# A change to a kernel

A Trainium2 kernel in raw Bass. Each change is traced through the code before it is run; then its result is given, and at the end why.

## The inputs

From the reference program:

~~~python
kernel_name = 'mk_gnn_preln_d4_gnn_r16_9e0f8b'
~~~

The reference program's inputs, by name, type and shape:

~~~text
x: float32 [6250, 96]
src: int32 [100000]
dst: int32 [100000]
L0_gnn_qW: float32 [96, 96]
L0_gnn_kW: float32 [96, 96]
L0_gnn_vW: float32 [96, 96]
L1_gnn_W: float32 [96, 96]
L1_gnn_b: float32 [96]
L3_gnn_W1: float32 [96, 96]
L3_gnn_b1: float32 [96]
L3_gnn_W2: float32 [96, 96]
L3_gnn_b2: float32 [96]
~~~

## The kernel

This version passes the check below. Parts that the changes do not touch are left out, as marked.

~~~python
from contextlib import ExitStack
import concourse.bass as bass
from concourse import mybir
ALU = mybir.AluOpType
ACT = mybir.ActivationFunctionType
AX = mybir.AxisListType
F32, F16, BF16, F8 = mybir.dt.float32, mybir.dt.float16, mybir.dt.bfloat16, mybir.dt.float8e4
I32, U16, U8 = mybir.dt.int32, mybir.dt.uint16, mybir.dt.uint8
P = 128
NODES, EDGES, D, HEADS = 6250, 100000, 96, 4
DH = D // HEADS
TILES = -(-NODES // P)
LAST = NODES - (TILES - 1) * P
GROUP = 2 * P
GROUPS = -(-NODES // GROUP)
WIDE = GROUPS * GROUP
PAIRS = (TILES + 1) // 2
# ... lines 18 to 23 stand in the diff
SCAN = 125
COLS = EDGES // SCAN
STRIDE = 16
CHUNK = 5
CHUNKS = GROUPS // CHUNK
# ... lines 29 to 31 left out
EARLY = (CHUNKS - 1) * CHUNK
# ... lines 33 to 38 left out
BODIES = TILES // RING
# ... lines 40 to 48 left out
EPS_LN, EPS_ATT, EPS_MSG = 1e-5, 1e-8, 1e-7
STEPS, ALPHA, BETA = 10, 0.1, 0.9
THETA = BETA ** STEPS + ALPHA * sum(BETA ** i for i in range(STEPS))
class Sig:
    def __init__(self, k, name, start=0):
        self.sem = k.top.enter_context(k.nc.semaphore(name))
        self.base = start
# ... lines 56 to 58 left out
    def at(self, n):
        return self.base + n
class Again(Sig):
    def __init__(self, k, old, n):
        self.sem, self.base = old.sem, n
# ... lines 64 to 68 left out
    def at(self, X, e):
        return X * self.per + (e + 1 + self.base)
class Kernel:
    def __init__(self, nc, top):
        self.nc, self.top, self.sigs = nc, top, []
        self.v, self.a, self.pe, self.pool, self.sp = nc.vector, nc.scalar, nc.tensor, nc.gpsimd, nc.sync
    def sig(self, name, start=0):
        return Sig(self, name, start)
    def buf(self, ctx, name, shape, dt):
        return ctx.enter_context(self.nc.sbuf_tensor(name, shape, dt))
    def bank(self, ctx, name, dt=F32):
        return ctx.enter_context(self.nc.psum_tensor(name, [P, 2048 // mybir.dt.size(dt)], dt))
    def settle(self, eng):
        eng.sem_inc(self.spare.sem, 1)
def over(ap, n):
    return ap.unsqueeze(2).to_broadcast([ap.shape[0], ap.shape[1], n])
def under(ap, n):
    return ap.unsqueeze(1).to_broadcast([ap.shape[0], n, ap.shape[1]])
def flat(ap):
    return ap.rearrange("p a d -> p (a d)")
def tiles_of(b):
    return slice(b * RING, (b + 1) * RING)
def signals(k):
    k.spare = k.sig("spare")
# ... lines 93 to 101 stand in the diff
    k.bound_in = k.sig("bound_in")
    k.rows_t, k.rows_sb, k.kv_zero = (k.sig(x) for x in ("rows_t", "rows_sb", "kv_zero"))
    k.rows_out = [k.sig(f"rows_out{h}") for h in range(2)]
    k.prepared = k.sig("prepared")
# ... lines 106 to 111 stand in the diff
    k.most_s, k.most_ps, k.verdict = (k.sig(x) for x in ("most_s", "most_ps", "verdict"))
def constants_and_loads(k, x_in, dst_in, ws):
# ... lines 114 to 119 stand in the diff
        pool.iota(k.count1[:], [[1, P]], base=1, channel_multiplier=0,
                  allow_small_or_imprecise_dtypes=True).then_inc(k.const_raw.sem, 1)
        pool.wait_ge(k.const_raw.sem, k.const_raw.at(1))
        pool.affine_select(out=k.ident[:], in_=k.ident[:], compare_op=ALU.not_equal, fill=1.0, base=0,
                           pattern=[[-1, P]], channel_multiplier=1)
        pool.affine_select(out=k.tri[:], in_=k.ones[:], compare_op=ALU.is_gt, fill=0.0, base=0,
# ... lines 126 to 136 left out
    def scalar():
# ... lines 138 to 142 left out
        for b_, w, bias in zip(k.wl, (w1, w31, w32), (b1, b31, b32)):
            a.dma_start(b_[0:D, :], w).then_inc(k.params_in.sem, 16)
            a.dma_start(b_[D:D + 1, :], bias.rearrange("(a n) -> a n", a=1)).then_inc(k.params_in.sem, 16)
    gpsimd(), vector(), scalar(), sync()
def load_edges(k, src_in, dst_in):
    v, a, pe, pool, sp = k.v, k.a, k.pe, k.pool, k.sp
    with ExitStack() as ctx:
        below = k.buf(ctx, "below", [SCAN, GROUPS], F32)
# ... lines 151 to 166 stand in the diff
            some = k.dall[:].rearrange("p (e s) -> p e s", s=STRIDE)[:, :, 0]
            v.tensor_tensor(less[:], under(some, GROUPS), over(bound[:], COLS // STRIDE), ALU.is_lt).then_inc(k.below.sem, 1)
            v.wait_ge(k.below.sem, k.below.at(1))
            v.tensor_reduce(below[:], less[:], AX.X, ALU.add).then_inc(k.below.sem, 1)
            v.wait_ge(k.first_ps.sem, k.first_ps.at(1))
# ... lines 172 to 178 stand in the diff
                    norm.scale(turn - 2)
                if 1 <= turn <= NORMED:
                    norm.variance(turn - 1)
                if turn < NORMED:
                    norm.center(turn)
        def tensor():
            pe.wait_ge(k.consts.sem, k.consts.at(1))
# ... lines 186 to 192 stand in the diff
            for g in range(early):
                load(a, g, k.ed, dst_in)
            for turn in range(NORMED + 1):
                if turn >= 1:
                    norm.deviation(turn - 1)
                if turn < NORMED:
                    norm.square(turn)
                for g in range(early + a_turn * turn, min(early + a_turn * (turn + 1), GROUPS)):
                    load(a, g, k.ed, dst_in)
        def sync():
            sp.wait_ge(k.first.sem, k.first.at(2))
            for g in range(GROUPS):
# ... lines 205 to 216 stand in the diff
        self.mean, self.var, self.rstd = k.col
    def center(self, b):
        k, v, t = self.k, self.k.v, tiles_of(b)
        v.tensor_reduce(self.mean[:, t], k.X[:, t, :], AX.X, ALU.add).then_inc(k.ln_sum.sem, 1)
        v.wait_ge(k.ln_sum.sem, k.ln_sum.at(b + 1))
        v.tensor_scalar(self.mean[:, t], self.mean[:, t], 1.0 / D, None, ALU.mult).then_inc(k.ln_mean.sem, 1)
        v.wait_ge(k.ln_mean.sem, k.ln_mean.at(b + 1))
        v.tensor_tensor(k.H[:, t, :], k.X[:, t, :], over(self.mean[:, t], D), ALU.subtract).then_inc(k.ln_cen.sem, 1)
    def square(self, b):
        k, a, t = self.k, self.k.a, tiles_of(b)
        a.wait_ge(k.ln_cen.sem, k.ln_cen.at(b + 1))
        a.square(k.T[:, t, :], k.H[:, t, :]).then_inc(k.ln_sq.sem, 1)
    def variance(self, b):
# ... lines 230 to 241 stand in the diff
        v.reciprocal(self.rstd[:, t], self.rstd[:, t]).then_inc(k.ln_rstd.sem, 1)
        v.wait_ge(k.ln_rstd.sem, k.ln_rstd.at(b + 1))
        v.scalar_tensor_tensor(k.H[:, t, :], k.H[:, t, :], 0.0, over(self.rstd[:, t], D),
# ... lines 245 to 251 stand in the diff
    def __init__(self, k, spare):
        super().__init__(k)
        self.spare = spare
    def of(self, turn):
        b = NORMED + turn // self.STEPS
        return (b, turn % self.STEPS) if b < BODIES else (None, None)
    def columns(self, turn):
        k, v = self.k, self.k.v
        b, step = self.of(turn)
        if step == 1:
# ... lines 262 to 275 stand in the diff
        if step is None:
            return
        if step == 3:
            return self.deviation(b)
        tiles = range(RING * b, RING * b + RING)
        if step == 0:
            for t in tiles:
                x = a.activation(k.H[:, t, :], k.X[:, t, :], ACT.Copy, accum_out=self.mean[:, t:t + 1])
            x.then_inc(k.ln_sum.sem, 1)
        if step == 1:
            a.wait_ge(k.ln_mean.sem, k.ln_mean.at(b + 1))
            for t in tiles:
                x = a.activation(k.H[:, t, :], k.X[:, t, :], ACT.Identity, bias=self.mean[:, t:t + 1])
            x.then_inc(k.ln_cen.sem, 1)
        if step == 2:
# ... lines 291 to 297 stand in the diff
                x = a.activation(k.H[:, t, :], k.H[:, t, :], ACT.Relu, scale=self.rstd[:, t:t + 1])
# ... lines 299 to 305 stand in the diff
        for turn in range(BODIES + 2):
            if turn >= 2:
                norm.scale(turn - 2)
# ... lines 309 to 313 left out
        for turn in range(BODIES + 1):
# ... lines 315 to 320 left out
class Linear:
# ... lines 322 to 334 left out
    def copies(self, i):
# ... lines 336 to 338 left out
        for h, (j0, j1) in enumerate(((0, 4), (4, RING))):
            a.wait_ge(k.lin_tr.sem, k.lin_tr.at(2 * i + h + 1))
            a.activation(k.aT[i % 2][0:D, j0 * P:j1 * P], self.tr[h][0:D, 0:(j1 - j0) * P],
                         ACT.Copy).then_inc(k.lin_copied.sem, 1)
# ... lines 343 to 351 left out
    def outputs(self, i, eng):
        k = self.k
        for j in range(RING):
            t = RING * i + j
            eng.wait_ge(k.lin_mm.sem, k.lin_mm.at(t + 1))
# ... lines 357 to 386 left out
class Folded:
# ... lines 388 to 409 left out
    def copy(self, b, h):
# ... lines 411 to 415 left out
        a.activation(k.aT[h][0:D, 0:(j1 - j0) * P], self.place(b, h)[0:D, 0:(j1 - j0) * P], ACT.Copy).then_inc(k.lin_copied.sem, 1)
# ... lines 417 to 425 left out
    def output(self, b, h):
        k, n = self.k, 2 * b + h
        j0, j1 = self.PARTS[h]
        eng, finish = self.finish[b // BODIES]
        eng.wait_ge(k.lin_mm.sem, k.lin_mm.at(n + 1))
# ... lines 431 to 444 left out
class Projection:
# ... lines 446 to 455 left out
    def squares(self):
# ... lines 457 to 459 left out
        pe.matmul(self.turned[:, 0:3 * D], k.ones[0:D, :], self.w2[:], start=True, stop=True).then_inc(k.q_unit_ps.sem, 1)
    def roots(self):
# ... lines 462 to 468 left out
        a.sqrt(unit[:], unit[:]).then_inc(k.q_root.sem, 1)
    def units(self):
# ... lines 471 to 473 left out
        v.tensor_scalar(unit[:].bitcast(I32), unit[:].bitcast(I32), EXPONENT, None, ALU.bitwise_and).then_inc(k.q_unit.sem, 1)
# ... lines 475 to 490 left out
        pool.memset(k.kv[:, TILES:BTILES, :, :], 0.0).then_inc(k.kv_zero.sem, 1)
# ... lines 492 to 494 left out
    def transposes(self, g):
# ... lines 496 to 498 left out
        pe.wait_ge(k.ln_h.sem, k.ln_h.at(self.tiles(g)[-1] // RING + 1))
# ... lines 500 to 502 left out
    def copy(self, g):
# ... lines 504 to 507 left out
        a.activation(k.aT[g % 2][0:D, 0:n * P], self.turned[0:D, 0:n * P], ACT.Copy).then_inc(k.lin_copied.sem, 1)
# ... lines 509 to 521 left out
    def high(self, g):
        k, a = self.k, self.k.a
        a.wait_ge(k.lin_mm.sem, k.lin_mm.at(g + 1))
        a.wait_ge(k.x_plus.sem, k.x_plus.at(self.tiles(g)[-1] // RING + 1))
# ... lines 526 to 534 left out
    def end(self):
        k = self.k
        for e in (k.v, k.a, k.pe, k.pool, k.sp):
            e.wait_ge(k.q_lo.sem, k.q_lo.at(GROUPS))
            e.wait_ge(k.q_per.sem, k.q_per.at(5))
            e.wait_ge(k.kv_zero.sem, k.kv_zero.at(2))
# ... lines 541 to 548 left out
def bucket_edges(k, projection):
    v, a, pe, pool, sp = k.v, k.a, k.pe, k.pool, k.sp
    with ExitStack() as ctx:
# ... lines 552 to 554 left out
        base = k.buf(ctx, "base", [P, GROUPS], F32)
# ... lines 556 to 559 left out
        count0_2 = k.buf(ctx, "count0_2", [P, P, 2], BF16)
        bt = [k.buf(ctx, f"bt{i}", [P, TWOS_RUN, TILES, 2], BF16) for i in range(2)]
        vals = [k.buf(ctx, f"vals{i}", [P, TWOS_RUN, TILES, 2], BF16) for i in range(2)]
        prod = k.buf(ctx, "prodb", [P, TWOS_RUN, TILES, 2], BF16)
        prod2 = k.buf(ctx, "prod2", [P, TWOS_RUN, EVEN // 2, 2], BF16)
        half = TWOS_RUN // 2
        near = [k.buf(ctx, f"near{i}", [P, 2, half, RUN], BF16) for i in range(2)]
# ... lines 567 to 572 stand in the diff
        rows16 = [k.buf(ctx, f"rows16_{h}", [P, 2, BTILES, g1 - g0], F16) for h, (g0, g1) in enumerate(parts)]
        identh = k.buf(ctx, "identh", [P, P], F16)
        warm = k.buf(ctx, "warm", [P, 1], F32)
# ... lines 576 to 580 left out
        half_d, lower = (spare[:, (2 + i) * GROUPS * RUN:(3 + i) * GROUPS * RUN].bitcast(I32).rearrange(
            "p (g r) -> p g r", r=RUN) for i in range(2))
        pc = k.bank(ctx, "pc2")
        pt = [pc[:].bitcast(F16), projection.turned[:].bitcast(F16)]
        n_early = 2 * -(-BTILES // TURN[0])
# ... lines 586 to 592 stand in the diff
            return row.rearrange("p (a t) -> p a t", t=2).unsqueeze(2).to_broadcast([P, TWOS_RUN, n, 2])
        def of_group(t, g):
            return in_twos(t[:, g, :], TILES)
        def moved(g, row, first, n):
            of = tiles01[:, :, g, 0:RUN]
            return bass.AP(of.tensor, of.offset + 2 * row + first, [of.ap[0], of.ap[1], [2, half], [1, n]])
        def vector():
            projection.squares()
            v.tensor_scalar(count0_2[:], over(k.count1[:], 2), 1.0, None, ALU.subtract)
# ... lines 602 to 607 stand in the diff
            v.tensor_scalar(half_d, k.ed[:], P, 8, ALU.bitwise_and, ALU.logical_shift_left)
            projection.roots()
            v.wait_ge(k.prepared.sem, k.prepared.at(1))
            v.tensor_scalar(valid, rel, float(GROUP - 1), None, ALU.is_le).then_inc(k.prepared.sem, 1)
# ... lines 612 to 619 left out
            v.scalar_tensor_tensor(lower, lower, float(FIRST_D * P), k.es[:], ALU.add, ALU.add).then_inc(k.prepared.sem, 1)
            v.wait_ge(k.prepared.sem, k.prepared.at(7))
            v.tensor_copy(tile_odd[:, :, 0:2 * RUN - 1], tile0[:, :, 1:2 * RUN]).then_inc(k.prepared.sem, 1)
            v.wait_ge(k.prepared.sem, k.prepared.at(8))
# ... lines 624 to 641 stand in the diff
            v.tensor_reduce(k.filled[:], pc[0:1, 0:2], AX.X, ALU.add).then_inc(k.filled_s.sem, 1)
        def decode(h):
            of = slice(*parts[h])
            v.wait_ge(k.slots_out.sem, k.slots_out.at(parts[h][1]))
            bits = placed[:, :, of].bitcast(U16)
# ... lines 647 to 658 left out
        def planes(h):
            of = slice(*parts[h])
            bits = placed[:, :, of].bitcast(U16)
            v.wait_ge(k.decoded.sem, k.decoded.at(2 * h + 1))
            v.tensor_copy(k.slots[:, 0, :, of], rows16[h][:, 0, :, :]).then_inc(k.planes.sem, 1)
            v.tensor_scalar(k.slots[:, 2, :, of], second[:, :, of], 1.0, None, ALU.max).then_inc(k.planes.sem, 1)
            v.tensor_scalar(k.slots[:, 1, :, of], bits, 11, HIGH_D - 1, ALU.logical_shift_right,
                            ALU.bitwise_and).then_inc(k.planes.sem, 1)
            v.tensor_scalar(k.slots[:, 3, :, of], bits, 7, LOW_D - 1, ALU.logical_shift_right,
                            ALU.bitwise_and).then_inc(k.planes.sem, 1)
        def vector_count(g):
# ... lines 670 to 674 left out
            v.tensor_tensor(bt[i][:], number_2[:].unsqueeze(1).to_broadcast([P, TWOS_RUN, TILES, 2]), of_group(tile1, g),
                            ALU.is_equal).then_inc(k.bt.sem, 1)
            if g >= 2:
                v.wait_ge(k.ranked.sem, k.ranked.at(g - 1))
            for to, row, first, n in ((near[i], half, 0, RUN), (far[i], 0, TWOS_RUN, TWOS_RUN)):
                v.tensor_tensor(to[:], tile1[:, g, first:].unsqueeze(1).unsqueeze(1).to_broadcast([P, 2, half, n]),
                                moved(g, row, first, n), ALU.is_equal).then_inc(k.same.sem, 1)
            v.wait_ge(k.bt.sem, k.bt.at(g + 1))
            if g >= 2:
                v.wait_ge(k.placed.sem, k.placed.at(g - 1))
            v.tensor_tensor(vals[i][:], bt[i][:], of_group(code[:].bitcast(BF16), g), ALU.mult).then_inc(k.val.sem, 1)
        def vector_before(g):
# ... lines 687 to 690 left out
            v.tensor_tensor(prod[:], bt[g % 2][:], before[g % 2][:].unsqueeze(1).to_broadcast([P, TWOS_RUN, TILES, 2]),
# ... lines 692 to 694 left out
        def vector_place(g):
            v.wait_ge(k.rank.sem, k.rank.at(g + 1))
# ... lines 697 to 712 stand in the diff
                    tensor_rank(turn - 1)
                if turn < GROUPS:
# ... lines 715 to 727 left out
            pe.matmul(pc[0:1, 0:2], k.ones[:, 0:1], k.full[:], start=True, stop=True).then_inc(k.full_ps.sem, 1)
# ... lines 729 to 739 left out
        def copy_rows(h, n0, n1, m):
            first = h * n_early
            a.wait_ge(k.rows_t.sem, k.rows_t.at(first + n1))
            a.activation(flat(k.slot_rows[0:m, first + n0:first + n1, :]), pt[h][0:m, 0:(n1 - n0) * P],
                         ACT.Copy).then_inc(k.rows_sb.sem, 1)
# ... lines 745 to 764 left out
        def tensor_place(g):
            pe.wait_ge(k.val.sem, k.val.at(g + 1))
# ... lines 767 to 792 stand in the diff
                if turn < GROUPS:
                    projection.high(turn)
                i = turn - EARLY - 1
                if 0 <= 8 * i < n_early:
# ... lines 797 to 803 stand in the diff
            of = k.slot_rows[0:m, h * n_early + n0:h * n_early + n1, :].rearrange("p (x i) e -> p i x e", i=2)
            for i in range(2):
# ... lines 806 to 818 left out
        for e in (v, a, pe, pool, k.sp):
            e.wait_ge(k.rows_out[0].sem, k.rows_out[0].at(64))
            e.wait_ge(k.planes.sem, k.planes.at(8))
# ... lines 822 to 837 left out
def attention_and_adjacency(k, ctx):
# ... lines 839 to 860 left out
    pr = k.bank(ctx, "pr")
# ... lines 862 to 895 left out
    def sync_step(X, c, first=False, chunks=CP):
# ... lines 897 to 936 left out
    def factors(X, e):
# ... lines 938 to 946 left out
        v.tensor_tensor(high_d[b][:], highs[:].unsqueeze(1).to_broadcast(high), sixteen.to_broadcast(high),
                        ALU.is_equal).then_inc(k.high_d.sem, 1)
        v.tensor_tensor(low_d[b][:], lows[:].unsqueeze(1).to_broadcast(low), place.to_broadcast(low),
                        ALU.is_equal).then_inc(k.parts_d.sem, 1)
        v.wait_ge(k.high_d.sem, k.high_d.at(X, b))
        v.tensor_tensor(high_d[b][:], high_d[b][:], half.to_broadcast(high), ALU.mult).then_inc(k.parts_d.sem, 1)
    def one_hots(X, e):
# ... lines 954 to 958 left out
        v.tensor_tensor(hs[i][:], k.count1[:].rearrange("p (a t) -> p a t", t=2).unsqueeze(1).to_broadcast(row_of),
                        ss[b][:, 0, g, :].unsqueeze(2).to_broadcast(row_of), ALU.is_equal).then_inc(k.hot.sem, 1)
        v.wait_ge(k.parts_d.sem, k.parts_d.at(X, 2 * b + 1))
        both = [P, CHUNK, HIGH_D, LOW_D // 2, 2]
        v.tensor_tensor(hd[i][:], high_d[b][:, g, :, :].unsqueeze(3).to_broadcast(both),
                        low_d[b][:, g, :, :].unsqueeze(2).to_broadcast(both), ALU.mult).then_inc(k.hot_d.sem, 1)
# ... lines 965 to 967 left out
    def vector_step(X, c, first=False, chunks=CP):
# ... lines 969 to 1010 left out
    def gpsimd_step(X, c, first=False, chunks=CP):
# ... lines 1012 to 1065 left out
    def tensor_step(X, c, first=False, chunks=CP):
# ... lines 1067 to 1082 left out
    def exponent(X, e):
# ... lines 1084 to 1086 left out
        a.activation(wv[i][:, :, D:D + HEADS], sc[i][:].rearrange("p (g h) -> p g h", h=HEADS), ACT.Exp,
                     scale=k.score_unit[:]).then_inc(k.exped.sem, 1)
    def copy_q(X, b):
        a.wait_ge(k.queried.sem, k.queried.at(X, CHUNKS * (b + 1) - 1 - CP))
        a.activation(flat(q2[b][:]), k.q2[:, 2 * X + b, :], ACT.Copy).then_inc(k.q_in.sem, 1)
    def widen(X, e):
        a.wait_ge(k.hot.sem, k.hot.at(X, e))
        a.wait_ge(k.summed.sem, k.summed.at(X, e - HOMES))
        a.activation(flat(hs_wide[e % HOMES][:]), hs[e % 2][:].rearrange("p g a t -> p (g a t)"),
                     ACT.Copy).then_inc(k.wide.sem, 1)
    def copy_kv(X, e):
# ... lines 1098 to 1100 left out
        for n in range(3):
            count = min(2, CHUNK - 2 * n)
            a.wait_ge(k.taken.sem, k.taken.at(X, 3 * e + n))
            a.activation(flat(kv[i][:, 2 * n:2 * n + count, :]), pk[n][:, 0:count * 2 * D],
                         ACT.Copy).then_inc(k.kv_out.sem, 1)
    def copy_sums(X, e):
# ... lines 1107 to 1109 left out
        a.activation(sums[b][:], pr[:, 0:AV], ACT.Copy).then_inc(k.totalled.sem, 1)
    def scalar_step(X, c, first=False, chunks=CP):
# ... lines 1112 to 1124 left out
    def paired(eng, step, lag=LAG, meanwhile=None):
# ... lines 1126 to 1136 left out
    def vector():
# ... lines 1138 to 1147 left out
        v.tensor_scalar(k.filled[:], k.filled[:], float(EDGES), None, ALU.is_equal).then_inc(k.most_s.sem, 1)
# ... lines 1149 to 1172 left out
    def scalar():
        paired(a, scalar_step, meanwhile=lambda: norm.square(0))
        norm.deviation(0)
        a.wait_ge(k.ln_h.sem, k.ln_h.at(1))
        a.activation(k.T[:, tiles_of(0), :], k.H[:, tiles_of(0), :], ACT.Exp).then_inc(k.exps.sem, 1)
    norm = Norm(k)
# ... lines 1179 to 1205 left out
        k.sig(x) for x in ("u_set", "exps", "prods", "hi", "res", "lo", "hi2", "res2", "lo2"))
# ... lines 1207 to 1231 left out
    def loads(self, i, r0=0):
# ... lines 1233 to 1278 left out
def softmax_dense(k, ps, bank, Y, Ua):
    v, a, pe = k.v, k.a, k.pe
    with ExitStack() as ctx:
# ... lines 1282 to 1287 left out
        norm = Norm(k)
# ... lines 1289 to 1293 left out
        def vector():
# ... lines 1295 to 1310 left out
            for i in range(BODIES):
                v.wait_ge(k.agg.sem, k.agg.at(i))
                tiles = tiles_of(i)
                for h, (j0, j1) in enumerate(Folded.PARTS):
# ... lines 1315 to 1322 left out
                    den, num, eps, inverse = (x[:, j0:j1] for x in (dn[:, :, 0, :], dn[:, :, 1, :], e[:], inv[:]))
# ... lines 1324 to 1332 left out
                    v.tensor_tensor(num, num, eps, ALU.add).then_inc(k.msg.sem, 1)
# ... lines 1334 to 1362 left out
        def scalar():
            for b in range(BODIES):
                t = tiles_of(b)
                if b:
                    a.wait_ge(k.ln_h.sem, k.ln_h.at(b + 1))
                    a.activation(k.T[:, t, :], k.H[:, t, :], ACT.Exp).then_inc(k.exps.sem, 1)
                a.wait_ge(k.exps.sem, k.exps.at(b + 1))
                a.activation(U[:, t, 0:D], k.T[:, t, :], ACT.Copy).then_inc(k.hi.sem, 1)
# ... lines 1371 to 1373 left out
                a.activation(U[:, t, 2 * D:3 * D], Y[:, t, :], ACT.Copy).then_inc(k.hi2.sem, 1)
# ... lines 1375 to 1377 left out
                a.activation(U[:, t, 3 * D:4 * D], Y[:, t, :], ACT.Copy, scale=LO).then_inc(k.lo2.sem, 1)
# ... lines 1379 to 1383 left out
        def scalar_sums():
            for i in range(BODIES):
                for j in range(RING):
                    a.wait_ge(k.free.sem, k.free.at(RING * i + j + 1 - RING))
                    a.wait_ge(k.done.sem, k.done.at(RING * i + j + 1))
                    a.activation(lo[:, j, :, :], halves(ps[j])[:, :, 1, :], ACT.Copy, scale=1.0 / LO).then_inc(k.low.sem, 1)
                tiles = tiles_of(i)
                a.wait_ge(k.deg0.sem, k.deg0.at(i + 1))
                a.sqrt(k.rc[:, tiles], k.rc[:, tiles]).then_inc(k.deg_sqrt.sem, 1)
# ... lines 1393 to 1397 left out
                a.activation(Ua[:, tiles, 0:D], k.T[:, tiles, :], ACT.Copy).then_inc(k.hi.sem, 1)
                a.wait_ge(k.res.sem, k.res.at(i + 1))
                a.activation(Ua[:, tiles, D:2 * D], k.T[:, tiles, :], ACT.Copy, scale=LO).then_inc(k.u_ready.sem, RING)
# ... lines 1401 to 1434 left out
        scalar(), vector(), scalar_sums(), tensor(), blocks.sync(early=1), first_loads()
# ... lines 1436 to 1444 left out
def degree_columns(k, unit, rc_is_there=False):
    v, a = k.v, k.a
    columns = (k.g, k.dinv) if rc_is_there else (k.g, k.dinv, k.rc)
    def vector():
# ... lines 1449 to 1455 left out
        v.wait_ge(k.deg_rec.sem, k.deg_rec.at(len(columns)))
# ... lines 1457 to 1462 left out
    def scalar():
        for n, t in enumerate(columns):
            a.wait_ge(k.deg0.sem, k.deg0.at(n + 1))
            a.sqrt(t[:], t[:]).then_inc(k.deg_sqrt.sem, 1)
# ... lines 1467 to 1473 left out
def begin(k, b):
    v, t = k.v, tiles_of(b)
    v.wait_ge(k.ln_h.sem, k.ln_h.at(b + 1))
    v.scalar_tensor_tensor(k.T[:, t, :], k.H[:, t, :], SCALE, over(k.rc[:, t], D), ALU.mult, ALU.mult).then_inc(k.begun.sem, 1)
    v.wait_ge(k.begun.sem, k.begun.at(b + 1))
    v.tensor_scalar(k.H[:, t, :], k.T[:, t, :], ALPHA, None, ALU.mult).then_inc(k.part.sem, 1)
def end_appnp(k, b):
# ... lines 1481 to 1483 left out
    v.tensor_tensor(k.X[:, t, :], k.X[:, t, :], k.T[:, t, :], ALU.add).then_inc(k.ln_x.sem, 1)
    v.wait_ge(k.ln_x.sem, k.ln_x.at(b + 1))
class Unit:
# ... lines 1487 to 1494 left out
    def sums(self):
        k, pe = self.k, self.k.pe
        pe.wait_ge(k.w2_set.sem, k.w2_set.at(1))
        pe.matmul(self.bank[:, 0:D], k.ones[0:D + 1, :], self.w2[:], start=True, stop=True).then_inc(k.unit_ps.sem, 1)
# ... lines 1499 to 1502 left out
    def root(self):
        k, a = self.k, self.k.a
        a.wait_ge(k.unit.sem, k.unit.at(1))
        a.sqrt(self.unit[:], self.unit[:]).then_inc(k.unit_root.sem, 1)
    def power(self):
        k, v, unit = self.k, self.k.v, self.unit
        v.wait_ge(k.unit_root.sem, k.unit_root.at(1))
        v.tensor_scalar(unit[:].bitcast(I32), unit[:].bitcast(I32), EXPONENT, None, ALU.bitwise_and).then_inc(k.unit.sem, 1)
# ... lines 1511 to 1514 left out
def appnp_and_convolutions(k, ctx, ps, bank, Ua, out):
# ... lines 1516 to 1523 left out
    norm = Norm(k)
# ... lines 1525 to 1528 left out
            sp.wait_ge(k.done.sem, k.done.at(RING * n["at"] + r + 1 - RING))
            k.settle(sp)
            sp.dma_start(k.ring[r][:, 0:WIDE], k.t_d[RING * n["body"] + r, :, :]).then_inc(k.ring_in[r].sem, 16)
    def products(n):
        for r in range(RING):
            pe.wait_ge(k.free.sem, k.free.at(RING * n["at"] + r + 1 - RING))
            pe.wait_ge(k.ring_in[r].sem, k.ring_in[r].at(16 * n["at"] + 16))
            k.settle(pe)
            w = k.ring[r][:, 0:WIDE].bitcast(F8).rearrange("p (g e h) -> p g e h", e=P, h=2)
            for t in range(TILES):
                if r == 0 and t == TILES - RING:
                    pe.wait_ge(k.u_ready.sem, k.u_ready.at(TILES * n["step"] + TILES))
# ... lines 1541 to 1557 left out
    def copies(n):
        for j in range(RING):
# ... lines 1560 to 1563 left out
            a.activation(lo[:, j, :], ps[j][:, D:2 * D], ACT.Copy, scale=1.0 / LO).then_inc(k.low.sem, 1)
            a.wait_ge(k.uf.sem, k.uf.at(of))
            k.settle(a)
            a.activation(flat(n["next"][:, tile, 0:D]), uf[j][:], ACT.Copy).then_inc(k.u_hi.sem, 1)
            a.wait_ge(k.u_res.sem, k.u_res.at(of))
            k.settle(a)
            a.activation(flat(n["next"][:, tile, D:2 * D]), res[j][:], ACT.Copy, scale=LO).then_inc(k.u_ready.sem, 1)
    def numbers(eng):
        def bodies(step, U, Un, first=0):
            if eng is pe:
                pe.wait_ge(k.u_ready.sem, k.u_ready.at(TILES * step + TILES - RING))
# ... lines 1575 to 1577 left out
        yield from bodies(0, Ua, Ub, 1 if eng in (pe, sp) else 0)
# ... lines 1579 to 1589 left out
    def last_rows():
        for n in last_numbers():
            b = n["body"]
            t = tiles_of(b)
            for j in range(RING):
# ... lines 1595 to 1598 left out
                v.scalar_tensor_tensor(k.T[:, RING * b + j, :], z[:, j, :], k.g[:, RING * b + j:RING * b + j + 1],
                                       k.H[:, RING * b + j, :], ALU.mult, ALU.add).then_inc(k.uf.sem, 1)
            v.wait_ge(k.uf.sem, k.uf.at(RING * n["at"] + RING))
# ... lines 1602 to 1605 left out
            v.wait_ge(k.ln_h.sem, k.ln_h.at(b + 1))
# ... lines 1607 to 1616 left out
    def last_copies():
        for n in last_numbers():
            b = n["body"]
            t = tiles_of(b)
            for j in range(RING):
# ... lines 1622 to 1624 left out
                a.activation(lo[:, j, :], ps[j][:, D:2 * D], ACT.Copy, scale=1.0 / LO).then_inc(k.low.sem, 1)
# ... lines 1626 to 1628 left out
            a.activation(Ua[:, t, 0:D], UD[:, t, :], ACT.Copy).then_inc(k.hi.sem, 1)
            a.wait_ge(k.res.sem, k.res.at(b + 1))
            a.activation(Ua[:, t, D:2 * D], k.T[:, t, :], ACT.Copy, scale=LO).then_inc(k.lo.sem, 1)
# ... lines 1632 to 1667 left out
    def vector():
        for i in range(both):
# ... lines 1670 to 1688 left out
            else:
                v.wait_ge(k.lin_out.sem, k.lin_out.at(2 * i + 2))
                v.tensor_tensor(UD[:, t, :], k.H[:, t, :], over(k.dinv[:, t], D), ALU.mult).then_inc(k.scaled.sem, 1)
# ... lines 1692 to 1696 left out
    def scalar():
        for i in range(both):
            b, t = i % BODIES, tiles_of(i % BODIES)
            for j in range(RING):
                a.wait_ge(k.free.sem, k.free.at(RING * i + j + 1 - RING))
                a.wait_ge(k.done.sem, k.done.at(RING * i + j + 1))
                a.activation(lo[:, j, :], ps[j][:, D:2 * D], ACT.Copy, scale=1.0 / LO).then_inc(k.low.sem, 1)
# ... lines 1704 to 1707 left out
            if i < BODIES:
                a.wait_ge(k.shrunk.sem, k.shrunk.at(b + 1))
                a.activation(Ub[:, t, 0:D], k.T[:, t, :], ACT.Copy).then_inc(k.hi2.sem, 1)
                a.wait_ge(k.res2.sem, k.res2.at(b + 1))
                a.activation(Ub[:, t, D:2 * D], k.T[:, t, :], ACT.Copy, scale=LO).then_inc(k.lo2.sem, 1)
# ... lines 1713 to 1743 left out
class Edges:
# ... lines 1745 to 1777 left out
    def sum(self, loads, key, width, attend=False):
# ... lines 1779 to 1804 left out
        def vector():
            v.memset(self.acc[:, :, 0:width], 0.0).then_inc(k.e_zero.sem, 1)
            v.wait_ge(k.e_zero.sem, k.e_zero.at(1))
            with v.Fori(0, COLS) as e:
# ... lines 1809 to 1816 left out
                with v.Fori(0, TILES) as b:
# ... lines 1818 to 1820 left out
                    v.tensor_scalar(self.hot[:], self.count0[:], self.rel[:], None, ALU.is_equal).then_inc(k.e_hot.sem, 1)
                    v.wait_ge(k.e_hot.sem, k.e_hot.at(TILES * e + b + 1))
                    v.tensor_scalar(self.rel[:], self.rel[:], float(P), None, ALU.subtract).then_inc(k.e_rel.sem, 1)
# ... lines 1824 to 1828 left out
        def scalar():
            with a.Fori(0, COLS) as e:
                a.wait_ge(k.e_clip.sem, k.e_clip.at(e + 1))
                a.activation(self.msg[:, D:D + HEADS], self.sc[:], ACT.Exp).then_inc(k.e_exp.sem, 1)
# ... lines 1833 to 1849 left out
            s.base += per * COLS
        for e in (v, a, pe, pool, k.sp):
# ... lines 1852 to 1858 stand in the diff
    q_d = k.nc.dram_tensor("e_qkv", [TILES * P, 3 * D], F32).ap()
    v.memset(k.X[:, TILES - 1, :], 0.0).then_inc(k.x_zero.sem, 1)
# ... lines 1861 to 1867 left out
    v.wait_ge(k.ln_h.sem, k.ln_h.at(0))
    v.tensor_tensor(k.X[:], k.X[:], k.H[:], ALU.add).then_inc(k.x_plus.sem, 1)
    for e in (v, a, k.pe):
        e.wait_ge(k.x_plus.sem, k.x_plus.at(BODIES + 1))
# ... lines 1872 to 1878 left out
    with ExitStack() as ctx:
        E = Edges(k, ctx, src_in, dst_in)
        wide = E.wide
        def step(ins, n=1):
# ... lines 1883 to 1895 left out
        a.wait_ge(k.ln_h.sem, k.ln_h.at(0))
        a.activation(wide[:, :, 0:D], k.H[:], ACT.Exp).then_inc(k.exps.sem, 1)
# ... lines 1898 to 1923 left out
        for s in range(STEPS):
# ... lines 1925 to 1927 left out
            v.tensor_tensor(k.T, k.T, k.H[:], ALU.add).then_inc(k.e_rows.sem, 1)
# ... lines 1929 to 1935 left out
        v.wait_ge(k.ln_h.sem, k.ln_h.at(0))
        for name, w, eng, finish in (("e_l3a", k.wl[1], a, relu_to_h), ("e_l3b", k.wl[2], v, relu_add_to_x)):
            v.tensor_tensor(k.T, k.H[:], over(k.dinv[:], D), ALU.mult).then_inc(k.e_rows.sem, 1)
# ... lines 1939 to 1946 left out
def gnn(nc, x_in, src_in, dst_in, qw, kw, vw, w1, b1, w31, b31, w32, b32, out):
    with ExitStack() as top:
# ... lines 1949 to 1957 left out
        k.X = k.buf(top, "X", [P, TILES, D], F32)
        k.H = k.buf(top, "H", [P, TILES, D], F32)
        k.R = k.buf(top, "T", [P, BTILES, D], F32)
        k.T = k.R[:, 0:TILES, :]
        k.ident = k.buf(top, "ident", [P, P], F32)
        k.identb = k.buf(top, "identb", [P, P], BF16)
        k.count1 = k.buf(top, "count1", [P, P], BF16)
        k.pid = k.buf(top, "pid", [P, 2], F32)
# ... lines 1966 to 1971 stand in the diff
        k.most = k.buf(top, "most_all", [P, 1], F32)
        k.full = k.buf(top, "full", [P, 2], F32)
        k.fits = k.buf(top, "fits", [1, 1], I32)
        k.filled = k.buf(top, "filled", [1, 1], F32)
        k.col = [k.buf(top, f"col{i}", [P, TILES], F32) for i in range(3)]
        k.aT = [k.buf(top, f"aT{i}", [P, RING * P], F32) for i in range(2)]
        k.wq = k.buf(top, "wq", [D, 3 * D], F32)
        k.wl = [k.buf(top, f"wl{i}", [D + 1, D], F32) for i in range(3)]
        with ExitStack() as ctx:
# ... lines 1981 to 1985 left out
            k.v_unit = k.buf(ctx, "v_unit", [P, 1], F32)
            k.bound = k.buf(ctx, "bound", [P, 2], F32)
# ... lines 1988 to 1993 stand in the diff
                for e in (v, a, pe, pool, sp):
                    e.wait_ge(k.params_in.sem, k.params_in.at(16 * 9))
# ... lines 1996 to 2001 left out
        before = [s.base for s in k.sigs]
        with nc.If(dense > 0):
            dense_layers(k, out)
        for s, base in zip(k.sigs, before):
# ... lines 2006 to 2026 left out
~~~

## The check

Each version is built for the chip and then run in the instruction-level simulator with its race detector on. The run must end, and the outputs must be finite and agree with the reference within bounds. A version can fail by a data race, a semaphore race, a deadlock, NaN or inf, wrong values, a read of memory that it has not written, or a refusal by the build. The simulator fills memory that was never written with NaN and refuses most reads of bytes that still belong to an earlier tile.

## Change 1, to the kernel above

~~~diff
--- before.py
+++ after.py
@@ -18,6 +18,7 @@
 BTILES = 2 * PAIRS
 RUN = 36
 TWOS_RUN = RUN // 2
+BY_V = 16
 EVEN = TILES // 4 * 4
 NORMED = 4
 CAP = P * RUN
@@ -93,9 +94,8 @@
     k.const_raw, k.consts, k.ident_b = k.sig("const_raw"), k.sig("consts"), k.sig("ident_b")
     k.x_zero, k.dall_in, k.x_in, k.params_in = (k.sig(x) for x in ("x_zero", "dall_in", "x_in", "params_in"))
     k.below, k.first_ps, k.first, k.edges_in = (k.sig(x) for x in ("below", "first_ps", "first", "edges_in"))
-    k.ln_x, k.ln_sum, k.ln_mean, k.ln_cen, k.ln_sq, k.ln_var, k.ln_vare, k.ln_std, k.ln_rstd, k.ln_h = (
-        k.sig(x) for x in ("ln_x", "ln_sum", "ln_mean", "ln_cen", "ln_sq", "ln_var", "ln_vare", "ln_std", "ln_rstd",
-                           "ln_h"))
+    k.ln_x, k.ln_sum, k.ln_mean, k.ln_cen, k.ln_sq, k.ln_var, k.ln_std, k.ln_rstd, k.ln_h = (
+        k.sig(x) for x in ("ln_x", "ln_sum", "ln_mean", "ln_cen", "ln_sq", "ln_var", "ln_std", "ln_rstd", "ln_h"))
     k.lin_tr, k.lin_copied, k.lin_mm, k.lin_out = (k.sig(x) for x in ("lin_tr", "lin_copied", "lin_mm", "lin_out"))
     k.x_plus, k.q_unit, k.q_unit_ps, k.q_root, k.q_scaled, k.q_per, k.q_hi, k.q_lo = (
         k.sig(x) for x in ("x_plus", "q_unit", "q_unit_ps", "q_root", "q_scaled", "q_per", "q_hi", "q_lo"))
@@ -106,6 +106,7 @@
     k.bt, k.val, k.counted, k.before, k.same, k.prod, k.ranked, k.rank, k.hot_r, k.placed, k.slots_out = (
         k.sig(x) for x in ("bt", "val", "counted", "before", "same", "prod", "ranked", "rank", "hot_r", "placed",
                            "slots_out"))
+    k.far_r, k.hot_a = k.sig("far_r"), k.sig("hot_a")
     k.codes, k.decoded, k.planes = k.sig("codes"), k.sig("decoded"), k.sig("planes")
     k.base1, k.full_s, k.full_ps, k.filled_s = (k.sig(x) for x in ("base1", "full_s", "full_ps", "filled_s"))
     attention_signals(k)
@@ -114,6 +115,7 @@
     v, a, pool, sp = k.v, k.a, k.pool, k.sp
     def gpsimd():
         pool.memset(k.ones[:], 1.0)
+        pool.memset(k.eps[:], EPS_LN)
         pool.memset(k.ident[:], 0.0)
         pool.iota(k.pid[:], [[P, 2]], base=1, channel_multiplier=1, allow_small_or_imprecise_dtypes=True)
         pool.iota(k.dpid[:], [[P, 2]], base=FIRST_D, channel_multiplier=1, allow_small_or_imprecise_dtypes=True)
@@ -151,16 +153,17 @@
         bound = k.buf(ctx, "below_bound", [SCAN, GROUPS], F32)
         less = k.buf(ctx, "less", [SCAN, GROUPS, COLS // STRIDE], BF16)
         first_f = k.buf(ctx, "first_fb", [1, GROUPS], F32)
-        first = k.buf(ctx, "first", [1, GROUPS], I32)
         pc = k.bank(ctx, "pc")
         norm = Norm(k)
-        early = 4
-        a_turn = 5
+        early = 5
+        a_turn = 4
         def gpsimd():
             pool.iota(bound[:], [[GROUP, GROUPS]], base=0, channel_multiplier=0,
                       allow_small_or_imprecise_dtypes=True).then_inc(k.bound_in.sem, 1)
             for b in range(NORMED):
-                add_h(k, b)
+                pool.wait_ge(k.ln_h.sem, k.ln_h.at(b + 1))
+                t = tiles_of(b)
+                pool.tensor_tensor(k.X[:, t, :], k.X[:, t, :], k.H[:, t, :], ALU.add).then_inc(k.x_plus.sem, 1)
         def vector():
             v.wait_ge(k.dall_in.sem, k.dall_in.at(16))
             v.wait_ge(k.bound_in.sem, k.bound_in.at(1))
@@ -172,7 +175,7 @@
             v.tensor_scalar(first_f[:], pc[0:1, 0:GROUPS], float(STRIDE), float(EDGES - CAP + STRIDE), ALU.mult,
                             ALU.min).then_inc(k.first.sem, 1)
             v.wait_ge(k.first.sem, k.first.at(1))
-            v.tensor_scalar(first[:], first_f[:], -float(STRIDE), 0.0, ALU.add, ALU.max).then_inc(k.first.sem, 1)
+            v.tensor_scalar(k.first_edge[:], first_f[:], -float(STRIDE), 0.0, ALU.add, ALU.max).then_inc(k.first.sem, 1)
             v.wait_ge(k.x_in.sem, k.x_in.at(32))
             for turn in range(NORMED + 2):
                 if turn >= 2:
@@ -186,7 +189,7 @@
             pe.wait_ge(k.below.sem, k.below.at(2))
             pe.matmul(pc[0:1, 0:GROUPS], k.ones[0:SCAN, 0:1], below[:], start=True, stop=True).then_inc(k.first_ps.sem, 1)
         def load(eng, g, buf_, arr):
-            at = eng.value_load(first[0:1, g:g + 1], min_val=0, max_val=EDGES - CAP)
+            at = eng.value_load(k.first_edge[0:1, g:g + 1], min_val=0, max_val=EDGES - CAP)
             eng.dma_start(buf_[:, g, :], arr[bass.ds(at, CAP)].rearrange("(p r) -> p r", p=P)).then_inc(k.edges_in.sem, 16)
         def scalar():
             a.wait_ge(k.first.sem, k.first.at(2))
@@ -205,12 +208,7 @@
                 load(sp, g, k.es, src_in)
         gpsimd(), vector(), tensor(), scalar(), sync()
         for e in (v, a, pe, pool, sp):
-            e.wait_ge(k.edges_in.sem, k.edges_in.at(32 * GROUPS))
             e.wait_ge(k.ln_h.sem, k.ln_h.at(NORMED))
-def add_h(k, b):
-    k.pool.wait_ge(k.ln_h.sem, k.ln_h.at(b + 1))
-    t = tiles_of(b)
-    k.pool.tensor_tensor(k.X[:, t, :], k.X[:, t, :], k.H[:, t, :], ALU.add).then_inc(k.x_plus.sem, 1)
 class Norm:
     def __init__(self, k):
         self.k = k
@@ -230,12 +228,10 @@
         k, v, t = self.k, self.k.v, tiles_of(b)
         v.wait_ge(k.ln_sq.sem, k.ln_sq.at(b + 1))
         v.tensor_reduce(self.var[:, t], k.T[:, t, :], AX.X, ALU.add).then_inc(k.ln_var.sem, 1)
-        v.wait_ge(k.ln_var.sem, k.ln_var.at(b + 1))
-        v.tensor_scalar(self.var[:, t], self.var[:, t], 1.0 / D, EPS_LN, ALU.mult, ALU.add).then_inc(k.ln_vare.sem, 1)
     def deviation(self, b):
         k, a, t = self.k, self.k.a, tiles_of(b)
-        a.wait_ge(k.ln_vare.sem, k.ln_vare.at(b + 1))
-        a.sqrt(self.rstd[:, t], self.var[:, t]).then_inc(k.ln_std.sem, 1)
+        a.wait_ge(k.ln_var.sem, k.ln_var.at(b + 1))
+        a.activation(self.rstd[:, t], self.var[:, t], ACT.Sqrt, bias=k.eps[:], scale=1.0 / D).then_inc(k.ln_std.sem, 1)
     def scale(self, b):
         k, v, t = self.k, self.k.v, tiles_of(b)
         v.wait_ge(k.ln_std.sem, k.ln_std.at(b + 1))
@@ -245,7 +241,7 @@
                                ALU.max, ALU.mult).then_inc(k.ln_h.sem, 1)
     def end(self):
         k = self.k
-        for s in (k.ln_sum, k.ln_mean, k.ln_cen, k.ln_sq, k.ln_var, k.ln_vare, k.ln_std, k.ln_rstd, k.ln_h):
+        for s in (k.ln_sum, k.ln_mean, k.ln_cen, k.ln_sq, k.ln_var, k.ln_std, k.ln_rstd, k.ln_h):
             s.base += BODIES
 class LateNorm(Norm):
     STEPS = 5
@@ -262,14 +258,15 @@
             t = tiles_of(b)
             v.wait_ge(k.ln_sum.sem, k.ln_sum.at(b + 1))
             v.tensor_scalar(self.mean[:, t], self.mean[:, t], -1.0 / D, None, ALU.mult).then_inc(k.ln_mean.sem, 1)
-        if step == 3:
-            t = tiles_of(b)
-            v.wait_ge(k.ln_sq.sem, k.ln_sq.at(b + 1))
-            v.tensor_scalar(self.var[:, t], self.var[:, t], 1.0 / D, EPS_LN, ALU.mult, ALU.add).then_inc(k.ln_vare.sem, 1)
         if step == 4:
             t = tiles_of(b)
             v.wait_ge(k.ln_std.sem, k.ln_std.at(b + 1))
             v.reciprocal(self.rstd[:, t], self.rstd[:, t]).then_inc(k.ln_rstd.sem, 1)
+        if turn % self.STEPS == 0 and NORMED <= NORMED + turn // self.STEPS - 1 < BODIES:
+            b = NORMED + turn // self.STEPS - 1
+            t = tiles_of(b)
+            v.wait_ge(k.ln_h.sem, k.ln_h.at(b + 1))
+            v.tensor_tensor(k.X[:, t, :], k.X[:, t, :], k.H[:, t, :], ALU.add).then_inc(k.x_plus.sem, 1)
     def rows(self, turn):
         k, a = self.k, self.k.a
         b, step = self.of(turn)
@@ -291,7 +288,7 @@
             a.wait_ge(k.ln_cen.sem, k.ln_cen.at(b + 1))
             for t in tiles:
                 x = a.activation(self.spare[:, t % RING, :], k.H[:, t, :], ACT.Square, accum_out=self.var[:, t:t + 1])
-            x.then_inc(k.ln_sq.sem, 1)
+            x.then_inc(k.ln_var.sem, 1)
         if step == 4:
             a.wait_ge(k.ln_rstd.sem, k.ln_rstd.at(b + 1))
             for t in tiles:
@@ -299,7 +296,7 @@
             x.then_inc(k.ln_h.sem, 1)
     def end(self):
         super().end()
-        self.k.ln_var.base -= BODIES - NORMED
+        self.k.ln_sq.base -= BODIES - NORMED
 def layernorm(k):
     norm = Norm(k)
     def vector():
@@ -567,6 +564,8 @@
         far = [k.buf(ctx, f"far{i}", [P, 2, half, TWOS_RUN], BF16) for i in range(2)]
         before = [k.buf(ctx, f"before{i}", [P, TILES, 2], BF16) for i in range(2)]
         rank = k.buf(ctx, "rankb", [P, RUN], BF16)
+        minus_rank = k.buf(ctx, "minus_rank", [P, RUN - 2 * BY_V], F32)
+        far_from = k.buf(ctx, "far_from", [P, TWOS_RUN - BY_V, P, 2], BF16)
         onerank = k.buf(ctx, "onerank", [P, TWOS_RUN, P, 2], BF16)
         placed = k.buf(ctx, "placed", [P, BTILES, GROUPS], BF16)
         parts = ((0, EARLY), (EARLY, GROUPS))
@@ -586,7 +585,6 @@
         pr = k.bank(ctx, "rank_ps")
         pp = [k.bank(ctx, f"pp{i}") for i in range(2)]
         po = k.bank(ctx, "po")
-        third = RUN // 3
         tile1 = tile0[:, :, RUN:]
         norm = LateNorm(k, flat(k.ed[:])[:, 0:RING * D].bitcast(F32).rearrange("p (t d) -> p t d", d=D))
         def in_twos(row, n):
@@ -602,6 +600,7 @@
             v.tensor_copy(number_2[:], over(k.count1[:, 0:TILES], 2))
             v.tensor_copy(identh[:], k.ident[:])
             v.memset(placed[:, TILES:BTILES, :], 0.0)
+            v.wait_ge(k.edges_in.sem, k.edges_in.at(32 * GROUPS))
             v.wait_ge(k.base1.sem, k.base1.at(2))
             v.tensor_tensor(rel, k.ed[:], over(base[:], RUN), ALU.subtract).then_inc(k.prepared.sem, 1)
             v.tensor_scalar(ti, k.es[:], 7, None, ALU.logical_shift_right).then_inc(k.prepared.sem, 1)
@@ -624,18 +623,18 @@
             v.tensor_tensor(code[:], lower, half_d, ALU.add).then_inc(k.prepared.sem, 1)
             v.wait_ge(k.prepared.sem, k.prepared.at(10))
             for turn in range(GROUPS + 1):
-                norm.columns(turn)
                 if turn:
                     vector_before(turn - 1)
+                norm.columns(turn)
                 if turn < GROUPS:
                     vector_count(turn)
                 if turn:
                     projection.low(turn - 1)
+                    if turn == GROUPS:
+                        planes(0)
                     vector_place(turn - 1)
                 if turn == EARLY + 1:
                     decode(0)
-                if turn == EARLY + 2:
-                    planes(0)
             decode(1)
             planes(1)
             v.wait_ge(k.full_ps.sem, k.full_ps.at(1))
@@ -697,16 +696,14 @@
             if g:
                 v.wait_ge(k.placed.sem, k.placed.at(g))
             ranks = in_twos(rank[:], P)
-            for r0 in range(0, TWOS_RUN, third // 2):
-                v.tensor_tensor(onerank[:, r0:r0 + third // 2, :, :],
-                                count0_2[:].unsqueeze(1).to_broadcast([P, third // 2, P, 2]),
-                                ranks[:, r0:r0 + third // 2, :, :], ALU.is_equal).then_inc(k.hot_r.sem, 1)
+            n = BY_V // 2
+            for r0 in range(0, BY_V, n):
+                v.tensor_tensor(onerank[:, r0:r0 + n, :, :], count0_2[:].unsqueeze(1).to_broadcast([P, n, P, 2]),
+                                ranks[:, r0:r0 + n, :, :], ALU.is_equal).then_inc(k.hot_r.sem, 1)
         def gpsimd():
             pool.iota(base[:], [[GROUP, GROUPS]], base=0, channel_multiplier=0,
                       allow_small_or_imprecise_dtypes=True).then_inc(k.base1.sem, 1)
             pool.memset(tile0, 0.0).then_inc(k.base1.sem, 1)
-            for b in range(NORMED, BODIES):
-                add_h(k, b)
         def tensor():
             for turn in range(GROUPS + 1):
                 if turn:
@@ -767,26 +764,45 @@
             if g:
                 pe.wait_ge(k.slots_out.sem, k.slots_out.at(g))
             for r in range(RUN):
-                if r % third == 0:
-                    pe.wait_ge(k.hot_r.sem, k.hot_r.at(3 * g + r // third + 1))
+                if r % BY_V == 0 and r < 2 * BY_V:
+                    pe.wait_ge(k.hot_r.sem, k.hot_r.at(2 * g + r // BY_V + 1))
+                if r == 2 * BY_V:
+                    pe.wait_ge(k.hot_a.sem, k.hot_a.at(g + 1))
                 t = pe.matmul(po[:, 0:TILES], onerank[:, r // 2, :, r % 2], vals[g % 2][:, r // 2, :, r % 2],
                               start=r == 0, stop=r == RUN - 1)
             t.then_inc(k.placed.sem, 1)
+        def scalar_place(g):
+            a.wait_ge(k.far_r.sem, k.far_r.at(2 * g + 1))
+            for r in range(RUN - 2 * BY_V):
+                t = a.activation(far_from[:, r // 2, :, r % 2], count0_2[:, :, 0], ACT.Square, bias=minus_rank[:, r:r + 1])
+            t.then_inc(k.far_r.sem, 1)
+            a.wait_ge(k.far_r.sem, k.far_r.at(2 * g + 2))
+            if g:
+                a.wait_ge(k.placed.sem, k.placed.at(g))
+            a.activation(onerank[:, BY_V:, :, :].rearrange("p a e t -> p (a e t)"),
+                         far_from[:].rearrange("p a e t -> p (a e t)"), ACT.Relu, bias=k.ones[:, 0:1],
+                         scale=-1.0).then_inc(k.hot_a.sem, 1)
         def scalar():
             for turn in range(GROUPS + 1):
                 g = turn - 1
                 if turn:
                     a.wait_ge(k.ranked.sem, k.ranked.at(g + 1))
                     if g:
-                        a.wait_ge(k.hot_r.sem, k.hot_r.at(3 * g))
+                        a.wait_ge(k.hot_r.sem, k.hot_r.at(2 * g))
+                    a.activation(minus_rank[:], pr[:, 2 * BY_V:RUN], ACT.Copy, scale=-1.0).then_inc(k.far_r.sem, 1)
                     a.activation(rank[:], pr[:, 0:RUN], ACT.Copy).then_inc(k.rank.sem, 1)
                 if turn < GROUPS:
                     a.wait_ge(k.counted.sem, k.counted.at(turn + 1))
                     if turn >= 2:
                         a.wait_ge(k.prod.sem, k.prod.at(2 * (turn - 2) + 1))
                     a.activation(before[turn % 2][:], over(pp[turn % 2][:, 0:TILES], 2), ACT.Copy).then_inc(k.before.sem, 1)
+                if turn:
+                    scalar_place(g)
+                if turn < GROUPS:
                     projection.copy(turn)
                     norm.rows(turn)
+                if turn == EARLY:
+                    a.activation(warm[:], k.ones[:, 0:1], ACT.Exp).then_inc(k.kv_zero.sem, 1)
                 if turn:
                     a.wait_ge(k.placed.sem, k.placed.at(g + 1))
                     a.activation(placed[:, 0:TILES, g:g + 1], po[:, 0:TILES].unsqueeze(2), ACT.Copy).then_inc(k.slots_out.sem, 1)
@@ -797,7 +813,6 @@
                     n1 = min(8 * i + 8, n_early)
                     copy_rows(0, 8 * i, n1, EARLY * min(TURN[0], BTILES - 4 * i * TURN[0]))
             copy_rows(1, 0, 4, CHUNK * TURN[1])
-            a.activation(warm[:], k.ones[:, 0:1], ACT.Exp).then_inc(k.kv_zero.sem, 1)
         def spread(h, n0, n1):
             to = k.rows_d[h].rearrange("(x t) g i e -> i (t g) x e", t=TURN[h])
             m = min(TURN[h], BTILES - n0 // 2 * TURN[h]) * (parts[h][1] - parts[h][0])
@@ -1852,7 +1867,7 @@
             e.wait_ge(k.e_acc.sem, k.e_acc.at(0))
 def general_layers(k, x_in, src_in, dst_in, out):
     v, a, sp = k.v, k.a, k.sp
-    for s in (k.ln_sum, k.ln_mean, k.ln_cen, k.ln_sq, k.ln_var, k.ln_vare, k.ln_std, k.ln_rstd, k.ln_h):
+    for s in (k.ln_sum, k.ln_mean, k.ln_cen, k.ln_sq, k.ln_var, k.ln_std, k.ln_rstd, k.ln_h):
         s.base += 1
     for e in (v, sp):
         e.wait_ge(k.added2.sem, k.added2.at(BODIES - 1))
@@ -1966,6 +1981,7 @@
         k.dpid = k.buf(top, "dpid", [P, 2], F32)
         k.tri = k.buf(top, "tri", [P, P], BF16)
         k.ones = k.buf(top, "ones", [P, P], F32)
+        k.eps = k.buf(top, "eps", [P, 1], F32)
         k.odeg = k.buf(top, "odeg", [P, BTILES], F32)
         k.ideg = k.buf(top, "ideg", [P, TILES], F32)
         k.ring = [k.buf(top, "ring_0", [P, SLOT], U8)]
@@ -1988,6 +2004,7 @@
             with ExitStack() as c2:
                 k.es = k.buf(c2, "es", [P, GROUPS, RUN], I32)
                 k.ed = k.buf(c2, "ed", [P, GROUPS, RUN], I32)
+                k.first_edge = k.buf(c2, "first", [1, GROUPS], I32)
                 k.dall = k.buf(c2, "dall", [SCAN, COLS], I32)
                 constants_and_loads(k, x_in, dst_in, (qw, kw, vw, w1, b1, w31, b31, w32, b32))
                 load_edges(k, src_in, dst_in)
~~~

### Trace

1. Diff in order.
   - New constant `BY_V = 16`.
   - `ln_vare` dropped; `far_r`, `hot_a` added.
   - `k.eps` memset on Pool.
   - load_edges: `first` becomes `k.first_edge` in c2; `early`/`a_turn` become 5/4; the end wait on `edges_in` goes; `add_h` is inlined for b < 4.
   - Norm: `variance` loses its affine op; `deviation` becomes a Sqrt activation with bias and scale.
   - LateNorm: `columns` loses step 3 and gains the X add; `rows` step 2 increments `ln_var`; `end` corrects `ln_sq`.
   - bucket_edges: new `minus_rank`, `far_from`; Vector waits on `edges_in`; `columns`, `planes(0)` move; `vector_place` makes two chunks; `scalar_place` is new; `copy`, `rows`, `warm` move.
   - `general_layers` drops `ln_vare`; `eps` and `first` are allocated.

2. Constants: NODES 6250 gives TILES 49, GROUPS 25, CHUNKS 5, EARLY 20. `STRIDE` and `CAP` do not change. NORMED is 4; `tiles_of` with 49 tiles and the projection indices fit RING 7, BODIES 7 (RING's own line is left out).

3. Does every group still get its `ed` load? `early` covers 0–4. `range(early + a_turn * turn, ...)` over turns 0..4 gives 5–8, 9–12, 13–16, 17–20, 21–24. All 25 are loaded once. The `es` loads stay on sync, so the total is 50 DMAs × 16 = 800 = `32 * GROUPS`, the full count Vector now waits for.

4. Can the DMAs outlive something they use? The ctx of load_edges frees `below`, `less` and the like while DMAs still land in `k.es` and `k.ed`. Those two live in c2, which stays open. The register source moved to `k.first_edge`, also in c2, written under that name before `first.at(2)`, which scalar waits for and sync waits for too. Nothing that is freed is still in use.

5. Who touches `ed`/`es` before the new wait? Vector's printed lines ahead of it write `count0_2`, `number_2`, `identh` and part of `placed`. `rel`, `ti`, `half_d` and the `k.es` addition follow it. Scalar writes `ed` through LateNorm's spare at `rows(2)`, after `counted.at(3)`, which follows Vector's preparation and so its `edges_in` wait. Some preparation lines and views (554–580, 612–619) are left out; the printed reads are all behind the wait.

6. `k.eps`: Pool writes it at the start of constants. Scalar's first `deviation(0)` waits `ln_var.at(1)`, by Vector, which earlier waited `bound_in.at(1)`, a Pool increment issued after the memset. The Trainium skill states Pool's cores are strict FIFO and an instruction completes only when all eight are done, so the later iota's completion covers the memset. Sqrt computes `func(scale*in+bias)`: sqrt(var/96 + 1e-5), the same value as before.

7. Norm counts. load_edges: Vector raises `ln_var` to 4. LateNorm `rows` step 2 for b = 4,5,6 raises it to 5,6,7 on scalar; `deviation(b)` waits b+1. Scalar increments only after `ln_h.at(4)`, so the two engines' increments cannot swap. `ln_sq` receives just 4, and `end` subtracts 7−4 = 3 after adding 7, giving 4. The accumulator write to `var` is followed by the wait on `ln_var`. Any other `ln_vare` use would lie in omitted lines; none is printed.

8. The X add on Vector. Turn 5: 4+1−1 = 4, so b=4; turn 10: b=5; turn 15: b=6; turn 0 gives 3 and turn 20 gives 7, both excluded. At turn 15 `of` returns (None, None), and no step compares equal, so the new block sets its own b. `ln_h.at(5)` comes from scalar's `rows(4)`. Could Vector's fifth `x_plus` overtake Pool's fourth? Pool's four adds precede `base1` on Pool's FIFO, and Vector waited `base1.at(2)`. The order holds. `high(14)` (tile 29, body 4) needs 5, supplied at Vector turn 5; `high(21)` needs 7, supplied at turn 15.

9. Does moving `columns` behind `vector_before` make a cycle? Vector turn 4: `vector_before(3)` needs scalar's `before` of turn 3; `columns(4)` needs `ln_std.at(5)` from scalar `rows(3)`. Scalar turn 3 needs `ranked.at(3)` (Vector turn 3), `hot_r.at(4)` (`vector_place(1)`, Vector turn 2), `counted.at(4)` (Vector turn 3), then `scalar_place(2)`: `placed.at(2)`, that is tensor_place(1), which needs `hot_r.at(4)` and `hot_a.at(2)`, the latter from scalar turn 2. Nothing reaches Vector turn 4. Turn 5's add waits on `rows(4)`, whose `ln_rstd` is Vector turn 4. No loop closes.

10. One-hot split. Vector writes onerank rows 0–7 and 8–15 (n = 8), `hot_r` 2g+1 and 2g+2. Tensor waits at r=0 for 2g+1, at r=16 for 2g+2, at r=32 for `hot_a` g+1; r//2 runs 0–7, 8–15, 16–17. Scalar's Relu writes `BY_V:` = rows 16–17. `far_from` [P, 2, P, 2] and `minus_rank` [P, 4] hold r = 0..3, ranks 32–35 from `pr[:, 32:36]`. All 36 are covered.

11. Values: Square gives (count0 − rank)², and Relu(1 − that) is 1 at equality and 0 for any other integer. bf16 rounding of a square at or above 1 cannot fall below 1. Operands are legal: [P,1] fp32 biases, SBUF output, PSUM source for the copy.

12. Hazards of `scalar_place`. `minus_rank` write: `far_r` 2g+1, waited; last Square: 2g+2, waited, so the next group's copy comes after all Squares. `far_from` reuse: scalar waits `placed.at(g+1)` at each turn's end, which needs `hot_a` g+1, so the Relu is done before the next Squares. onerank reuse: `placed.at(g)` precedes the Relu. `pr`: the minus copy precedes the `rank` copy on scalar's FIFO, so `rank`'s increment covers it. `rank` itself is overwritten only after `hot_r.at(2g)`. First trip g=0: `count0_2` was written by Vector long before the products that lead to `ranked.at(1)`.

13. `planes(0)` now at turn 25, after `decode(0)` at turn 21 and before `decode(1)`; `decoded.at(1)` was needed by turn 22 previously. Eight `planes` increments remain. `warm` at turn 20 still adds one to `kv_zero`; the printed wait wants both, at 2. LateNorm's Sqrt work ended by turn 14, and a table switch changes no value. Space grows by about 1 KiB; the total cannot be formed.

14. Weighing: no fault was followed to an end. The riskiest new access is Scalar's write into onerank rows 16–17 beside Tensor's reads, closed by `a.wait_ge(k.placed.sem, k.placed.at(g))` and `pe.wait_ge(k.hot_a.sem, k.hot_a.at(g + 1))`. Residual doubt lies in omitted lines. The forecast is a pass.

Verdict before the run: it passes the check (chance of passing: 82 in 100).

### Result

The version passed the check.

## Why change 1 passed

A near version deadlocked:

~~~text
DeadlockException: Deadlock detected!
simulate(): machine quiescent with 57 timeline(s) still parked — deadlock:
  core 0 I-1582: parked on SemWait { wait: SyncWait { sync_type: semaphore, id: 140, ant_name: Some("bt"), wait_mode: sem_ge_imm, wait_value: Some(2), wait_reg: None }, receive_overhead_ns: 29 }
~~~

From that version to this one:

~~~diff
--- before.py
+++ after.py
@@ -801,7 +801,7 @@
                 if turn < GROUPS:
                     projection.copy(turn)
+                    norm.rows(turn)
                 if turn == EARLY:
                     a.activation(warm[:], k.ones[:, 0:1], ACT.Exp).then_inc(k.kv_zero.sem, 1)
-                    norm.rows(turn)
                 if turn:
                     a.wait_ge(k.placed.sem, k.placed.at(g + 1))
~~~

The place where it could most easily break is the hand-over between `norm.columns(turn)` on Vector and `norm.rows(turn)` on Scalar. Scalar calls `norm.rows(turn)` under `if turn < GROUPS:`, so turn 0 does step 0 of body 4 and raises `ln_sum` to 5. Vector's `norm.columns(1)` waits for exactly that before it can issue `vector_count(1)`.

In the near version the call sits inside `if turn == EARLY:`, so it runs only at turn 20. There `of(20)` gives body 4 + 20 // 5 = 8, not below 7, and returns `(None, None)`, so `rows` returns at once. No late step ever runs and `ln_sum` stays at 4. Vector is in order and stops in `columns(1)`, after one `vector_count`; `bt` stays at 1.

The message shows a wait for `bt` at 2, which only `vector_count(1)` could meet. The parked instruction is likely Tensor's count, whose lines are left out; Vector's own `bt` wait lies behind its block. The rule comes from the code: every turn's row step must be issued on Scalar. On a chip the same unmet wait would hang the near version (not run).

The rest holds too: `k.hot_a` and `k.placed` order the split one-hot rows, and `k.edges_in` is waited for before the edges are read.

The trace in hindsight. Step 9 decided it: it follows `columns(4)` to `rows(3)` and the turn 5 addition to `rows(4)`, the hand-over that the near version cuts. It assumes `rows` runs each turn, as the printed call under `if turn < GROUPS:` does, without saying that this placement is what matters. Recounted: 25 groups loaded, 50 DMAs making 800, `hot_r` two per group, `x_plus` additions at turns 5, 10 and 15, `ln_sq` corrected to 4.

Steps 2, 5, 7, 9 and 13 lean partly on left-out lines: RING, preparation views, other `ln_vare` uses, `projection.copy` and the space total. The pass settles these for the simulator and build only.

To carry over. When a change inserts a conditional block into an unrolled two-engine turn loop, check the nesting of each neighbouring call and match, for the first turns, each engine's wait to the other engine's increment that must still be issued.
